# A change to a kernel

A Trainium2 kernel in Tile for eight cores. Each change is traced through the code before it is run; then its result is given, and at the end why.

## The inputs

From the reference program:

~~~python
kernel_name = 'mk_flamingo_gated_d1_seqx_r4_1186a5'
~~~

The reference program's inputs, by name, type and shape, before any split over the cores:

~~~text
x: bfloat16 [32, 256, 256]
ctx_2048: bfloat16 [32, 77, 512]
g_xattn: bfloat16 [1]
g_ffn: bfloat16 [1]
L0_xattn_Wq: bfloat16 [256, 1024]
L0_xattn_Wkv: bfloat16 [512, 2048]
L0_xattn_null_kv: bfloat16 [2, 64]
L0_xattn_Wout: bfloat16 [1024, 256]
L0_xattn_ln_scale: bfloat16 [256]
L0_xattn_ln_bias: bfloat16 [256]
L0_ffn_Wr: bfloat16 [256, 32]
L0_ffn_br: bfloat16 [32]
L0_ffn_Wg_s: bfloat16 [256, 128]
L0_ffn_bg_s: bfloat16 [128]
L0_ffn_Wu_s: bfloat16 [256, 128]
L0_ffn_bu_s: bfloat16 [128]
L0_ffn_Wd_s: bfloat16 [128, 256]
L0_ffn_bd_s: bfloat16 [256]
L0_ffn_Wg: bfloat16 [32, 256, 128]
L0_ffn_bg: bfloat16 [32, 128]
L0_ffn_Wu: bfloat16 [32, 256, 128]
L0_ffn_bu: bfloat16 [32, 128]
L0_ffn_Wd: bfloat16 [32, 128, 256]
L0_ffn_bd: bfloat16 [32, 256]
~~~

## The kernel

This version passes the check below.

~~~python
import concourse.bass as bass
import concourse.tile as tile
from concourse import mybir
from concourse.kernels.custom_comms.mesh import tile_mesh_allgather_device
BF = mybir.dt.bfloat16
F32 = mybir.dt.float32
ALU = mybir.AluOpType
ACTF = mybir.ActivationFunctionType
AX = mybir.AxisListType
def input_shard_spec():
    ax = ("core_a", "core_b", "hbm")
    return {"x": (ax, None, None), "ctx_2048": (ax, None, None)}
def kernel(tc, ins, outs):
    nc = tc.nc
    ins = {k: v[tuple(slice(None) for _ in v.shape)] for k, v in ins.items()}
    out = outs[0][:, :, :]
    NB, J = 4, 78
    with (
        tc.sbuf_pool(name="per", bufs=1) as per,
        tc.sbuf_pool(name="rot", bufs=2) as rot,
        tc.psum_pool(name="ps", bufs=1) as ps,
        tc.tile_pool(name="dr", bufs=1, space=bass.MemoryType.DRAM) as dr,
    ):
        pel = [None]
        def MM(*a, **k):
            r = nc.tensor.matmul(*a, **k)
            pel[0] = r.ins
            return r
        def TR(**k):
            r = nc.tensor.transpose(**k)
            pel[0] = r.ins
            return r
        class Rec:
            def __init__(self, eng):
                self.eng, self.ins = eng, None
            def __getattr__(self, name):
                f = getattr(self.eng, name)
                def run(*a, **k):
                    r = f(*a, **k)
                    self.ins = r.ins
                    return r
                return run
        dve = Rec(nc.vector)
        NBUF = {"w": 3, "a": 2, "x": 1, "y0": 1, "y1": 1}
        rings = {"w": [0, ["w"]], "a": [0, ["a", "y0", "a", "y1", "x"]]}
        marks = set()
        def P(ring, shape, dt, name):
            r = rings[ring]
            tag = r[1][r[0] % len(r[1])]
            r[0] += 1
            return ps.tile(shape, dt, tag=tag, bufs=NBUF[tag], name=name)
        def W(shape, dt=F32, name="w"):
            return P("w", shape, dt, name)
        def A(shape, dt=F32, name="a"):
            return P("a", shape, dt, name)
        cx = per.tile([77, 4, 512], BF, tag="cx", name="cx")
        cv = ins["ctx_2048"].rearrange("b m c -> m b c")
        nc.sync.dma_start(out=cx[:, :, 0:256], in_=cv[:, :, 0:256])
        nc.sync.dma_start(out=cx[:, :, 256:512], in_=cv[:, :, 256:512])
        nkt = per.tile([128, 1], BF, name="nkt")
        nkd = ins["L0_xattn_null_kv"].rearrange("t (d o) -> t d o", o=1)
        nc.scalar.dma_start(out=nkt[0:64, :], in_=nkd[0])
        nc.scalar.dma_start(out=nkt[64:128, :], in_=nkd[0])
        xs = per.tile([128, 8, 256], BF, name="xs")
        xv = ins["x"].rearrange("b (s p) d -> p (b s) d", p=128)
        wkv = per.tile([128, 4, 2048], BF, tag="wkv", name="wkv")
        wkv_d = ins["L0_xattn_Wkv"].rearrange("(k p) f -> p k f", p=128)
        nc.sync.dma_start(out=wkv[:, :, 0:256], in_=wkv_d[:, :, 0:256])
        nc.sync.dma_start(out=xs[:, 0:2], in_=xv[:, 0:2])
        nc.sync.dma_start(out=wkv[:, :, 256:512], in_=wkv_d[:, :, 256:512])
        nc.sync.dma_start(out=wkv[:, :, 512:1024], in_=wkv_d[:, :, 512:1024])
        nc.sync.dma_start(out=xs[:, 2:8], in_=xv[:, 2:8])
        wq = per.tile([128, 2, 1024], BF, name="wq")
        nc.sync.dma_start(out=wq[:], in_=ins["L0_xattn_Wq"].rearrange("(k p) f -> p k f", p=128))
        V = per.tile([J, NB, 16, 65], BF, name="V")
        nc.gpsimd.memset(V[:, :, :, 64:65], 1.0)
        nvd = ins["L0_xattn_null_kv"][1:2, :].unsqueeze(1).to_broadcast([1, 64, 64])
        nc.sync.dma_start(out=wkv[:, :, 1024:1536], in_=wkv_d[:, :, 1024:1536])
        nc.sync.dma_start(out=wkv[:, :, 1536:2048], in_=wkv_d[:, :, 1536:2048])
        nc.sync.dma_start(out=V[77:78, :, :, 0:64].rearrange("p b h d -> p (b h) d"), in_=nvd)
        wo = per.tile([128, 8, 256], BF, name="wo")
        nc.sync.dma_start(out=wo[:], in_=ins["L0_xattn_Wout"].rearrange("(k p) f -> p k f", p=128))
        gg = per.tile([128, 2], BF, name="gg")
        nc.sync.dma_start(out=gg[:, 0:1], in_=ins["g_xattn"].unsqueeze(0).to_broadcast([128, 1]))
        nc.sync.dma_start(out=gg[:, 1:2], in_=ins["g_ffn"].unsqueeze(0).to_broadcast([128, 1]))
        lsb = per.tile([128, 2, 256], BF, name="lsb")
        nc.sync.dma_start(out=lsb[:, 0, :], in_=ins["L0_xattn_ln_scale"].unsqueeze(0).to_broadcast([128, 256]))
        nc.sync.dma_start(out=lsb[:, 1, :], in_=ins["L0_xattn_ln_bias"].unsqueeze(0).to_broadcast([128, 256]))
        brb = per.tile([128, 32], BF, name="brb")
        nc.sync.dma_start(out=brb[:], in_=ins["L0_ffn_br"].unsqueeze(0).to_broadcast([128, 32]))
        wr = per.tile([128, 2, 32], BF, name="wr")
        nc.sync.dma_start(out=wr[:], in_=ins["L0_ffn_Wr"].rearrange("(p k) e -> p k e", k=2))
        bias_n = per.tile([66, 128], BF, name="bias_n")
        nc.sync.dma_start(out=bias_n[0:32, :], in_=ins["L0_ffn_bg"])
        nc.sync.dma_start(out=bias_n[32:33, :], in_=ins["L0_ffn_bg_s"].unsqueeze(0))
        nc.sync.dma_start(out=bias_n[33:65, :], in_=ins["L0_ffn_bu"])
        nc.sync.dma_start(out=bias_n[65:66, :], in_=ins["L0_ffn_bu_s"].unsqueeze(0))
        wg = per.tile([128, 33, 2, 128], BF, name="wg")
        wu = per.tile([128, 33, 2, 128], BF, name="wu")
        wd = per.tile([128, 33, 256], BF, name="wd")
        nc.sync.dma_start(out=wg[:, 32], in_=ins["L0_ffn_Wg_s"].rearrange("(p k) i -> p k i", k=2))
        nc.sync.dma_start(out=wu[:, 32], in_=ins["L0_ffn_Wu_s"].rearrange("(p k) i -> p k i", k=2))
        nc.sync.dma_start(out=wd[:, 32], in_=ins["L0_ffn_Wd_s"])
        bda = per.tile([33, 256], BF, name="bda")
        nc.sync.dma_start(out=bda[0:32, :], in_=ins["L0_ffn_bd"])
        nc.sync.dma_start(out=bda[32:33, :], in_=ins["L0_ffn_bd_s"].unsqueeze(0))
        for s in range(0, 32, 8):
            nc.sync.dma_start(out=wg[:, s:s + 8], in_=ins["L0_ffn_Wg"][s:s + 8].rearrange("e (p k) i -> p e k i", k=2))
            nc.sync.dma_start(out=wu[:, s:s + 8], in_=ins["L0_ffn_Wu"][s:s + 8].rearrange("e (p k) i -> p e k i", k=2))
            nc.sync.dma_start(out=wd[:, s:s + 8], in_=ins["L0_ffn_Wd"][s:s + 8].rearrange("e i h -> i e h"))
        zero = per.tile([128, 512], BF, name="zero")
        dve.memset(zero[:], 0.0)
        warm = W([128, 512], name="warm")
        for _ in range(8):
            MM(warm[:], lhsT=zero[:, 0:128], rhs=zero[:], start=True, stop=True)
        ident = per.tile([128, 128], BF, name="ident")
        dve.memset(ident[:], 0.0)
        nc.gpsimd.affine_select(out=ident[:], in_=ident[:], compare_op=ALU.not_equal, fill=1.0,
                                base=0, pattern=[[-1, 128]], channel_multiplier=1)
        mhalf = per.tile([128, 2], F32, name="mhalf")
        dve.memset(mhalf[:], -0.5)
        wT = per.tile([33, 1024], BF, name="wT")
        wdram = dr.tile([32, 1024], BF, name="wdram")
        xnT = per.tile([128, 2, 1024], BF, name="xnT")
        x1 = per.tile([128, 8, 256], F32, name="x1")
        cT = per.tile([128, 4, NB * 77], BF, name="cT")
        kT = per.tile([128, 8, NB, J], BF, name="kT")
        sel = per.tile([128, 8, J], BF, name="sel")
        mwide = per.tile([128, 8, 128], BF, name="mwide")
        bgu = per.tile([128, 66], F32, name="bgu")
        bgh = per.tile([128, 33], F32, name="bgh")
        tg = per.tile([128, 2], F32, name="tg")
        ls2 = per.tile([128, 256], F32, name="ls2")
        lb2 = per.tile([128, 256], F32, name="lb2")
        dve.memset(sel[:], 0.0)
        dve.memset(mwide[:], 0.0)
        dve.memset(wT[32:33, :], 1.0)
        def const1():
            for base in (0, -64):
                nc.gpsimd.affine_select(out=sel[:], in_=sel[:], compare_op=ALU.not_equal, fill=-1.0,
                                        base=base, pattern=[[-1, 8], [0, J]], channel_multiplier=1)
        def const2():
            nc.scalar.activation(out=tg[:], in_=gg[:], func=ACTF.Tanh)
            dve.tensor_scalar(out=ls2[:], in0=lsb[:, 0, :], scalar1=tg[:, 0:1], scalar2=None, op0=ALU.mult)
            dve.tensor_scalar(out=lb2[:], in0=lsb[:, 1, :], scalar1=tg[:, 0:1], scalar2=None, op0=ALU.mult)
        def biasT():
            pb = A([128, 66], BF, name="pb")
            TR(out=pb[:], in_=bias_n[:], identity=ident[0:66, 0:66])
            dve.tensor_copy(out=bgu[:], in_=pb[:])
            dve.tensor_scalar(out=bgh[:], in0=pb[:, 0:33], scalar1=0.5, scalar2=None, op0=ALU.mult)
        pows = [None]
        def ln_stats(src, n, eps, tag):
            st = rot.tile([128, n, 6], F32, tag=tag + "st", name="st")
            mv = rot.tile([128, n, 2], F32, tag=tag + "mv", name="mv", bufs=4)
            rs = rot.tile([128, n], F32, tag=tag + "rs", name="rs", bufs=4)
            for i, s in enumerate(src):
                dve.bn_stats(out=st[:, i, :], in_=s)
                dve.bn_aggr(out=mv[:, i, :], in_=st[:, i, :])
            nc.gpsimd.tensor_scalar(out=rs[:], in0=mv[:, :, 1], scalar1=float(eps), scalar2=None, op0=ALU.add)
            pows[0] = nc.gpsimd.tensor_tensor(out=rs[:], in0=rs[:], in1=mhalf[:, 0:n], op=ALU.pow)
            return mv, rs
        def ln1_stats(b):
            with tc.issue_after(dve.ins):
                ln1_stats_(b)
        def ln1_stats_(b):
            mv, rs = ln_stats([xs[:, 2 * b + i, :] for i in range(2)], 2, 1e-5, "l1")
            xn = rot.tile([128, 2, 256], BF, tag="xn", name="xn", bufs=4)
            for i in range(2):
                dve.tensor_scalar(out=xn[:, i, :], in0=xs[:, 2 * b + i, :], scalar1=mv[:, i, 0:1],
                                        scalar2=rs[:, i:i + 1], op0=ALU.subtract, op1=ALU.mult)
            xns[b] = xn
        xns = {}
        def ln1(b):
            xn = xns[b]
            pt = W([128, 2, 256], BF, name="pt")
            with tc.issue_after(pel[0]):
                for i in range(2):
                    for k in range(2):
                        TR(out=pt[:, k, i * 128:(i + 1) * 128], in_=xn[:, i, k * 128:(k + 1) * 128],
                           identity=ident[:])
            dve.tensor_copy(out=xnT[:, :, b * 256:(b + 1) * 256], in_=pt[:])
        def ctxT():
            dve.tensor_copy(out=kT[:, :, :, 77], in_=nkt[:].unsqueeze(2).to_broadcast([128, 8, NB]))
            for kk in range(2):
                pc = W([128, 2, NB, 78], BF, name="pc")
                for k in range(2):
                    for b in range(NB):
                        c0 = (2 * kk + k) * 128
                        TR(out=pc[:, k, b, 0:77], in_=cx[:, b, c0:c0 + 128], identity=ident[0:77, 0:77])
                nc.scalar.copy(out=cT[:, 2 * kk:2 * kk + 2].rearrange("p k (b j) -> p (k b) j", j=77),
                               in_=pc[:, :, :, 0:77].rearrange("p k b j -> p (k b) j"))
        def kproj(m):
            pk = W([128, NB, 77], name="pk")
            for k in range(4):
                mm = MM(pk[:].rearrange("p b j -> p (b j)"), lhsT=wkv[:, k, m * 128:(m + 1) * 128],
                                 rhs=cT[:, k], start=k == 0, stop=k == 3)
            nc.scalar.copy(out=kT[:, m, :, 0:77], in_=pk[:])
            return mm
        def vproj0(hh):
            pv = W([77, 512], name="pv")
            for k in range(4):
                MM(pv[:], lhsT=cT[:, k, 0:77], rhs=wkv[:, k, 1024 + hh * 512:1024 + (hh + 1) * 512],
                                 start=k == 0, stop=k == 3)
            nc.scalar.copy(out=V[0:77, 0, hh * 8:(hh + 1) * 8, 0:64], in_=pv[:].rearrange("p (h d) -> p h d", h=8))
        def vproj(c, hh):
            r0, nr = c * 128, (128, 103)[c]
            pv = W([128, 512], name="pv")
            for k in range(4):
                MM(pv[0:nr, :], lhsT=cT[:, k, 77 + r0:77 + r0 + nr],
                                 rhs=wkv[:, k, 1024 + hh * 512:1024 + (hh + 1) * 512], start=k == 0, stop=k == 3)
            vs = rot.tile([128, 512], BF, tag="vs", name="vs")
            nc.scalar.copy(out=vs[0:nr, :], in_=pv[0:nr, :])
            for b in range(1, 4):
                lo, hi = max(r0, (b - 1) * 77), min(r0 + nr, b * 77)
                if lo < hi:
                    nc.sync.dma_start(out=V[lo - (b - 1) * 77:hi - (b - 1) * 77, b, hh * 8:(hh + 1) * 8, 0:64],
                                      in_=vs[lo - r0:hi - r0, :].rearrange("p (h d) -> p h d", h=8))
        qTs = {}
        def qproj(b, j):
            if j == 0:
                qTs[b] = rot.tile([128, 8, 256], BF, tag="qT", name="qT", bufs=3)
            pq = A([128, 2, 256], name="pq")
            for i in range(2):
                m = 2 * j + i
                for k in range(2):
                    MM(pq[:, i, :], lhsT=wq[:, k, m * 128:(m + 1) * 128],
                                     rhs=xnT[:, k, b * 256:(b + 1) * 256], start=k == 0, stop=k == 1)
            nc.scalar.mul(out=qTs[b][:, 2 * j:2 * j + 2, :], in_=pq[:], mul=0.125)
        def attn(b):
            for j in range(4):
                qproj(b, j)
                yield
            qT = qTs[b]
            mT = rot.tile([128, 256], BF, tag="mT", name="mT")
            for tt in range(2):
                t = 2 * b + tt
                for q in range(2):
                    ss = [A([128, 4, J], name="s%d" % o) for o in range(2)]
                    for i in range(4):
                        p = 4 * q + i
                        for o in range(2):
                            MM(ss[o][:, i, :], lhsT=qT[64 * o:64 * o + 64, p, tt * 128:(tt + 1) * 128],
                                             rhs=kT[64 * o:64 * o + 64, p, b, :], start=True, stop=True)
                    for o in range(2):
                        dve.reduce_max(out=mwide[:, t, 64 * o + 4 * q:64 * o + 4 * q + 4], in_=ss[o][:], axis=AX.X)
                    yield
            pm = A([128, 256], BF, name="pm")
            with tc.issue_after(pel[0]):
                for tt in range(2):
                    TR(out=pm[:, tt * 128:(tt + 1) * 128], in_=mwide[:, 2 * b + tt, :], identity=ident[:])
            dve.tensor_copy(out=mT[:], in_=pm[:])
            yield
            eT = rot.tile([J, 8, 2, 256], BF, tag="eT", name="eT")
            for q in range(4):
                ss = [A([J, 512], name="sT%d" % o) for o in range(2)]
                for i in range(2):
                    p = 2 * q + i
                    for o in range(2):
                        MM(ss[o][:, i * 256:(i + 1) * 256], lhsT=kT[64 * o:64 * o + 64, p, b, :],
                                         rhs=qT[64 * o:64 * o + 64, p, :], start=True, stop=False)
                    for o in range(2):
                        MM(ss[o][:, i * 256:(i + 1) * 256], lhsT=sel[64 * o:64 * o + 64, p, :],
                                         rhs=mT[64 * o:64 * o + 64, :], start=False, stop=True)
                for o in range(2):
                    act_chain(nc.scalar.activation, out=eT[:, 2 * q:2 * q + 2, o, :],
                              in_=ss[o][:].rearrange("p (i t) -> p i t", i=2), func=ACTF.Exp)
            marks.add(b)
            yield
            obs = []
            with tc.issue_after(pows[0].ins):
                for t in (2 * b, 2 * b + 1):
                    nc.gpsimd.tensor_tensor(out=x1[:, t, :], in0=xs[:, t, :], in1=lb2[:], op=ALU.add)
            for tt in range(2):
                ob = rot.tile([128, 16, 64], BF, tag="ob", name="ob")
                obs.append(ob)
                for h0, g in ((0, 6), (6, 6), (12, 4)):
                    po = A([128, g, 65], name="po")
                    for i in range(g):
                        h = h0 + i
                        MM(po[:, i, :], lhsT=eT[:, h // 2, h % 2, tt * 128:(tt + 1) * 128],
                                         rhs=V[:, b, h, :], start=True, stop=True)
                    rr = rot.tile([128, g], F32, tag="rr%d" % g, name="rr")
                    dve.reciprocal(out=rr[:], in_=po[:, :, 64])
                    dve.tensor_tensor(out=ob[:, h0:h0 + g, :], in0=po[:, :, 0:64],
                                            in1=rr[:].unsqueeze(2).to_broadcast([128, g, 64]), op=ALU.mult)
                    yield
            oTs = []
            for tt in range(2):
                pt = A([128, 8, 128], BF, name="pt2")
                obf = obs[tt][:].rearrange("p h d -> p (h d)")
                for k in range(8):
                    TR(out=pt[:, k, :], in_=obf[:, k * 128:(k + 1) * 128], identity=ident[:])
                oT = rot.tile([128, 8, 128], BF, tag="oT", name="oT")
                nc.scalar.copy(out=oT[:], in_=pt[:])
                oTs.append(oT)
                yield
            x2 = rot.tile([128, 2, 256], BF, tag="x2", name="x2")
            for tt in range(2):
                t = 2 * b + tt
                px = A([128, 256], name="px")
                for k in range(8):
                    MM(px[:], lhsT=oTs[tt][:, k, :], rhs=wo[:, k, :], start=k == 0, stop=k == 7)
                mv, rs = ln_stats([px[:]], 1, 1e-6, "lo")
                tmp = rot.tile([128, 256], F32, tag="tmp", name="tmp")
                dve.scalar_tensor_tensor(out=tmp[:], in0=px[:], scalar=mv[:, 0, 0:1], in1=ls2[:],
                                               op0=ALU.subtract, op1=ALU.mult)
                dve.scalar_tensor_tensor(out=x1[:, t, :], in0=tmp[:], scalar=rs[:, 0:1], in1=x1[:, t, :],
                                               op0=ALU.mult, op1=ALU.add)
                yield
            mv, rs = ln_stats([x1[:, 2 * b + i, :] for i in range(2)], 2, 1e-5, "l2")
            for tt in range(2):
                t = 2 * b + tt
                dve.tensor_scalar(out=x2[:, tt, :], in0=x1[:, t, :], scalar1=mv[:, tt, 0:1], scalar2=rs[:, tt:tt + 1],
                                        op0=ALU.subtract, op1=ALU.mult)
            yield
            p2 = A([128, 2, 256], BF, name="p2")
            with tc.issue_after(pel[0]):
                for tt in range(2):
                    for k in range(2):
                        TR(out=p2[:, k, tt * 128:(tt + 1) * 128], in_=x2[:, tt, k::2], identity=ident[:])
            dve.tensor_copy(out=x2T[:, :, b * 256:(b + 1) * 256], in_=p2[:])
            yield
            pl = A([128, 2, 32], name="pl")
            with tc.issue_after(pel[0]):
                for tt in range(2):
                    t = 2 * b + tt
                    for k in range(2):
                        MM(pl[:, tt, :], lhsT=x2T[:, k, t * 128:(t + 1) * 128], rhs=wr[:, k, :],
                                         start=k == 0, stop=k == 1)
            lg = rot.tile([128, 2, 32], F32, tag="lg", name="lg")
            dve.tensor_tensor(out=lg[:], in0=pl[:], in1=brb[:].unsqueeze(1).to_broadcast([128, 2, 32]), op=ALU.add)
            af = rot.tile([128, 2, 32], F32, tag="af", name="af")
            nc.scalar.activation(out=lg[:], in_=lg[:], func=ACTF.Tanh, scale=0.5)
            dve.tensor_scalar(out=af[:], in0=lg[:], scalar1=0.5, scalar2=0.5, op0=ALU.mult, op1=ALU.add)
            m8 = rot.tile([128, 2, 8], F32, tag="m8", name="m8")
            rp = rot.tile([128, 2, 32], F32, tag="rp", name="rp")
            sm = rot.tile([128, 2], F32, tag="sm", name="sm")
            for tt in range(2):
                dve.max(out=m8[:, tt, :], in_=af[:, tt, :])
                dve.match_replace(out=rp[:, tt, :], in_to_replace=m8[:, tt, :], in_values=af[:, tt, :], imm_value=0.0)
            dve.reduce_sum(out=sm[:], in_=m8[:], axis=AX.X)
            dve.tensor_scalar(out=sm[:], in0=sm[:], scalar1=1e-9, scalar2=None, op0=ALU.add)
            dve.reciprocal(out=sm[:], in_=sm[:])
            dve.tensor_tensor(out=af[:], in0=af[:], in1=rp[:], op=ALU.subtract)
            wb = rot.tile([128, 2, 32], BF, tag="wb", name="wb")
            dve.tensor_tensor(out=wb[:], in0=af[:], in1=sm[:].unsqueeze(2).to_broadcast([128, 2, 32]), op=ALU.mult)
            yield
            pw = A([32, 256], BF, name="pw")
            with tc.issue_after(pel[0]):
                for tt in range(2):
                    TR(out=pw[:, tt * 128:(tt + 1) * 128], in_=wb[:, tt, :], identity=ident[:])
            dve.tensor_copy(out=wT[0:32, b * 256:(b + 1) * 256], in_=pw[:])
            nc.sync.dma_start(out=wdram[:, b * 256:(b + 1) * 256], in_=wT[0:32, b * 256:(b + 1) * 256])
            yield
        last_act = [None]
        tanh_form = [False]
        ffn_on = [False]
        NHEAD = 8
        def act_chain(f, **kw):
            if last_act[0] is None:
                r = f(**kw)
            else:
                with tc.issue_after(last_act[0]):
                    r = f(**kw)
            last_act[0] = r.ins
        def ffn_pair(bs):
            head = [32] + list(range(NHEAD))
            items = [(e, bs[:1]) for e in head] + [(e, bs) for e in range(NHEAD, 32)] + [(e, bs[1:]) for e in head]
            ys = {}
            pend = []
            def down(e, bl, h):
                for c, b in enumerate(bl):
                    first = b not in ys
                    if first:
                        ys[b] = ps.tile([128, 2, 256], F32, tag="y%d" % (b % 2), bufs=1, name="y")
                    for t in range(2):
                        MM(ys[b][:, t, :], lhsT=h[:, (2 * c + t) * 128:(2 * c + t + 1) * 128], rhs=wd[:, e, :],
                           start=first and t == 0, stop=False, skip_group_check=True)
            def finish(b):
                y = ys[b]
                of = rot.tile([128, 2, 256], BF, tag="of", name="of")
                for t in range(2):
                    MM(y[:, t, :], lhsT=wT[:, (2 * b + t) * 128:(2 * b + t + 1) * 128], rhs=bda[:],
                       start=False, stop=t == 1, skip_group_check=True)
                for t in range(2):
                    dve.scalar_tensor_tensor(out=of[:, t, :], in0=y[:, t, :], scalar=tg[:, 1:2],
                                             in1=x1[:, 2 * b + t, :], op0=ALU.mult, op1=ALU.add)
                ev = rot.tile([128, 8, 512], BF, tag="eT", name="ev")
                tile_mesh_allgather_device(tc, ev[:], of[:].rearrange("p t d -> p (t d)"),
                                           "R P F -> S P R F", replica_groups=[list(range(8))])
                ov = out.rearrange("(r c) (s p) d -> r p c s d", r=8, p=128)
                for r in range(8):
                    nc.sync.dma_start(out=ov[r, :, b], in_=ev[:, r].rearrange("p (t d) -> p t d", t=2))
            for n, (e, bl) in enumerate(items):
                T, t0 = 256 * len(bl), 256 * bl[0]
                if e < 32 and e % 4 == 0:
                    wbc = rot.tile([128, 4, 512], BF, tag="wbc", name="wbc", bufs=4)
                    nc.sync.dma_start(out=wbc[:, :, 0:T],
                                      in_=wdram[e:e + 4, t0:t0 + T].unsqueeze(0).to_broadcast([128, 4, T]))
                if len(bl) == 1:
                    gu = W([128, 2, 256], name="gu")
                    g, u = gu[:, 0, :], gu[:, 1, :]
                else:
                    g, u = W([128, 512], name="g")[:], W([128, 512], name="u")[:]
                for w_, p_ in ((wg, g), (wu, u)):
                    for k in range(2):
                        MM(p_, lhsT=w_[:, e, k, :], rhs=x2T[:, k, t0:t0 + T], start=k == 0, stop=k == 1)
                gb = rot.tile([128, 512], BF, tag="gb", name="gb", bufs=3)
                h1 = rot.tile([128, 512], BF, tag="h1", name="h1", bufs=4)
                tform = tanh_form[0]
                if tform:
                    th = rot.tile([128, 512], F32, tag="th", name="th", bufs=2)
                    act_chain(nc.scalar.activation, out=gb[:, 0:T], in_=g, func=ACTF.Identity, bias=bgh[:, e:e + 1], scale=0.5)
                    act_chain(nc.scalar.activation, out=th[:, 0:T], in_=g, func=ACTF.Tanh, bias=bgh[:, e:e + 1], scale=0.5)
                else:
                    act_chain(nc.scalar.activation, out=gb[:, 0:T], in_=g, func=ACTF.Silu, bias=bgu[:, e:e + 1])
                dve.scalar_tensor_tensor(out=h1[:, 0:T], in0=u, scalar=bgu[:, 33 + e:34 + e], in1=gb[:, 0:T],
                                         op0=ALU.add, op1=ALU.mult)
                h = h1
                if tform:
                    h = rot.tile([128, 512], BF, tag="h2", name="h2", bufs=2)
                    dve.scalar_tensor_tensor(out=h[:, 0:T], in0=th[:, 0:T], scalar=1.0, in1=h1[:, 0:T],
                                             op0=ALU.add, op1=ALU.mult)
                if e < 32:
                    hw = rot.tile([128, 512], BF, tag="h", name="h", bufs=5)
                    eng = nc.gpsimd if n % 2 == 0 or tform else dve
                    eng.tensor_tensor(out=hw[:, 0:T], in0=h[:, 0:T], in1=wbc[:, e % 4, 0:T], op=ALU.mult)
                    h = hw
                pend.append((e, bl, h))
                if len(pend) > 3:
                    down(*pend.pop(0))
                if n == len(items) - len(head) + 3:
                    finish(bs[0])
                yield
            for q in pend:
                down(*q)
            finish(bs[1])
            yield
        def ffn_last(b):
            t0 = b * 256
            hs = rot.tile([128, 512], BF, tag="hs", name="hs", bufs=1)
            hk = [per.tile([128, 16, 512], BF, tag="wkv", name="hk")]
            hk += [rot.tile([128, 8, 512], BF, tag="eT", name="hk") for _ in range(2)]
            ys = {}
            order = [32] + list(range(32))
            def hsel(e):
                if e == 32:
                    return hs[:]
                return hk[0][:, e, :] if e < 16 else hk[e // 8 - 1][:, e % 8, :]
            def down(e, t):
                MM(ys[t], lhsT=hsel(e)[:, t * 128:(t + 1) * 128], rhs=wd[:, e, :],
                   start=e == 32, stop=False)
            def bias(t):
                MM(ys[t], lhsT=wT[:, t0 + t * 128:t0 + (t + 1) * 128], rhs=bda[:], start=False, stop=True)
            def finish(t):
                of = rot.tile([128, 256], BF, tag="ofl", name="ofl")
                dve.scalar_tensor_tensor(out=of[:], in0=ys[t], scalar=tg[:, 1:2], in1=x1[:, 2 * b + t, :],
                                         op0=ALU.mult, op1=ALU.add)
                if t < 3:
                    ev = rot.tile([128, 8, 256], BF, tag="qT", name="evl", bufs=3)
                else:
                    ev = per.tile([128, 8, 256], BF, tag="cx", name="evl")
                tile_mesh_allgather_device(tc, ev[:], of[:], "R P F -> S P R F", replica_groups=[list(range(8))])
                ov = out.rearrange("(r c) (s p) d -> c s p r d", r=8, p=128)
                for r in range(0, 8, 2):
                    nc.sync.dma_start(out=ov[b + t // 2, t % 2, :, r:r + 2], in_=ev[:, r:r + 2])
            yl = ps.tile([128, 256], F32, tag="y0", bufs=1, name="yl")
            ys[0] = yl[:]
            pend = []
            for n, e in enumerate(order):
                if e < 32 and e % 4 == 0:
                    wbc = rot.tile([128, 4, 512], BF, tag="wbc", name="wbc", bufs=4)
                    nc.sync.dma_start(out=wbc[:], in_=wdram[e:e + 4, t0:t0 + 512].unsqueeze(0).to_broadcast([128, 4, 512]))
                g, u = W([128, 512], name="g"), W([128, 512], name="u")
                for p_, w_ in ((g, wg), (u, wu)):
                    for k in range(2):
                        MM(p_[:], lhsT=w_[:, e, k, :], rhs=x2T[:, k, t0:t0 + 512], start=k == 0, stop=k == 1)
                gb = rot.tile([128, 512], BF, tag="gb", name="gb", bufs=3)
                act_chain(nc.scalar.activation, out=gb[:], in_=g[:], func=ACTF.Silu, bias=bgu[:, e:e + 1])
                h1 = hs if e == 32 else rot.tile([128, 512], BF, tag="h1", name="h1", bufs=4)
                dve.scalar_tensor_tensor(out=h1[:], in0=u[:], scalar=bgu[:, 33 + e:34 + e], in1=gb[:],
                                         op0=ALU.add, op1=ALU.mult)
                if e < 32:
                    eng = nc.gpsimd if e % 2 == 1 and e < 30 else dve
                    eng.tensor_tensor(out=hsel(e), in0=h1[:], in1=wbc[:, e % 4, :], op=ALU.mult)
                pend.append(e)
                if len(pend) > 3:
                    e = pend.pop(0)
                    down(e, 0)
                yield
            for e in pend:
                down(e, 0)
            bias(0)
            finish(0)
            for t, tag in ((1, "y1"), (2, "x"), (3, "y0")):
                yl = ps.tile([128, 256], F32, tag=tag, bufs=1, name="yl")
                ys[t] = yl[:]
                for e in order:
                    down(e, t)
                bias(t)
                finish(t)
            yield
        def seq(*gens):
            for g in gens:
                yield from g
        def call(f, *a):
            f(*a)
            yield
        def merge(a, b, na, nb_):
            live = [a, b]
            while live:
                for g, n in ((a, na), (b, nb_)):
                    if g in live:
                        for _ in range(n):
                            if next(g, "end") == "end":
                                live.remove(g)
                                break
        def hp(g, off):
            while True:
                with tc.high_priority(off):
                    if next(g, "end") == "end":
                        return
                yield
        def zipped(a, b, na, nb_):
            while True:
                for _ in range(na):
                    if next(a, "end") == "end":
                        return
                take(b, nb_)
        def take(g, n):
            for _ in range(n):
                if next(g, "end") == "end":
                    return
        ctxT()
        kproj(0)
        kproj(1)
        ln1_stats(0)
        const1()
        for m in range(2, 8):
            kproj(m)
            if m == 5:
                ln1(0)
        for b in range(1, 4):
            ln1_stats(b)
        x2T = per.tile([128, 2, 1024], BF, tag="cx", name="x2T")
        a0, a1, a2, a3 = attn(0), attn(1), attn(2), attn(3)
        take(a0, 4)
        h0, h1 = hp(a0, 150), a1
        fill = [call(vproj0, 0), call(vproj0, 1), call(const2), call(ln1, 1), call(vproj, 0, 0), call(vproj, 0, 1)]
        for f in fill:
            take(h0, 1)
            take(f, 1)
        for _ in range(5):
            take(h0, 1)
            take(h1, 1)
        take(call(biasT), 1)
        for _ in range(4):
            take(h0, 1)
            take(h1, 1)
        take(call(vproj, 1, 0), 1)
        take(h0, 1)
        take(h1, 1)
        take(call(vproj, 1, 1), 1)
        while 1 not in marks:
            take(h1, 1)
        take(h0, 1)
        take(h1, 1)
        take(call(ln1, 2), 1)
        take(h0, 1)
        take(h1, 1)
        take(call(ln1, 3), 1)
        take(h0, 9)
        rings["a"] = [0, ["a", "y1", "a", "x"]]
        r1 = hp(h1, 150)
        f = ffn_pair([0, 1])
        n = 0
        while next(r1, "end") != "end":
            take(r1, 0)
            if n < NHEAD + 1:
                take(f, 1)
            else:
                take(a2, 1)
            n += 1
        rings["a"] = [0, ["a", "a", "x"]]
        ffn_on[0] = True
        merge(f, hp(seq(a2, a3), 150), 2, 3)
        rings["w"] = [0, ["w", "a", "w", "x", "a", "w"]]
        take(ffn_last(2), 99)
~~~

## The check

Each version is built for the chip and then run in the instruction-level simulator with its race detector on. The run must end, and the outputs must be finite and agree with the reference within bounds. A version can fail by a data race, a semaphore race, a deadlock, NaN or inf, wrong values, a read of memory that it has not written, or a refusal by the build. The simulator fills memory that was never written with NaN and refuses most reads of bytes that still belong to an earlier tile. Tile gives a tile its slot at its first write; tiles of one tag take their slots in the order in which the code first writes them, while other ready work may be reordered; a deadlock over slots is found when the kernel is built. The race detector takes semaphore waits and drains, with what follows from them, as order. Queue order serves between TensorE's matmuls and transposes, except in the row-tile case below; on another engine it does not order a compute instruction's write after an earlier compute instruction's read, whatever the distance. It also counts as data races, when nothing orders them, two engines on one PSUM bank and 32-partition quadrant, reads included; two matmuls from different row tiles of one tiling mode into one bank and quadrant; and two Pool instructions in which different Q7 cores both read or both write the same 16 partitions, the cores being counted from each operand's start partition. A wait on an engine's compute instruction covers its earlier compute instructions. Most reads of SBUF or PSUM bytes last written under another tensor's name are refused, padding included.

## Change 1, to the kernel above

~~~diff
--- before.py
+++ after.py
@@ -363,6 +363,11 @@
                 with tc.issue_after(last_act[0]):
                     r = f(**kw)
             last_act[0] = r.ins
+        wpre = {}
+        def load_wbc_last(g4):
+            wbc = rot.tile([128, 4, 512], BF, tag="wbc", name="wbc", bufs=4)
+            nc.sync.dma_start(out=wbc[:], in_=wdram[4 * g4:4 * g4 + 4, 512:1024].unsqueeze(0).to_broadcast([128, 4, 512]))
+            wpre[g4] = wbc
         def ffn_pair(bs):
             head = [32] + list(range(NHEAD))
             items = [(e, bs[:1]) for e in head] + [(e, bs) for e in range(NHEAD, 32)] + [(e, bs[1:]) for e in head]
@@ -431,6 +436,9 @@
                     down(*pend.pop(0))
                 if n == len(items) - len(head) + 3:
                     finish(bs[0])
+                if n == len(items) - 5:
+                    for g4 in range(2):
+                        load_wbc_last(g4)
                 yield
             for q in pend:
                 down(*q)
@@ -469,8 +477,9 @@
             pend = []
             for n, e in enumerate(order):
                 if e < 32 and e % 4 == 0:
-                    wbc = rot.tile([128, 4, 512], BF, tag="wbc", name="wbc", bufs=4)
-                    nc.sync.dma_start(out=wbc[:], in_=wdram[e:e + 4, t0:t0 + 512].unsqueeze(0).to_broadcast([128, 4, 512]))
+                    if e // 4 not in wpre:
+                        load_wbc_last(e // 4)
+                    wbc = wpre[e // 4]
                 g, u = W([128, 512], name="g"), W([128, 512], name="u")
                 for p_, w_ in ((g, wg), (u, wu)):
                     for k in range(2):
~~~

### Trace

1. The hunks, in order.
   - Hunk 1 adds the dict `wpre` and `load_wbc_last(g4)`. It takes a `wbc` tile (tag `wbc`, 4 slots) and fills it by a sync DMA from `wdram[4*g4:4*g4+4, 512:1024]`.
   - Hunk 2, in `ffn_pair`, calls it for `g4` 0 and 1 when `n == len(items) - 5`, before the `yield`.
   - Hunk 3, in `ffn_last`, replaces the in-place load by a lookup in `wpre`, loading only absent groups.

2. Shapes and indices. `ffn_last(2)` has `t0 = 512`, so its old source was `wdram[e:e+4, 512:1024]`. With `e = 4*g4` the new source is the same, broadcast to [128, 4, 512] bf16, which is the tile's shape. Groups 0 to 7 cover rows 0 to 31 of the [32, 1024] tensor. The reads `wbc[:, e % 4, :]` keep their meaning. The DMA is DRAM to SBUF on the sync queue without cast, and a source may repeat. Operand form closes.

3. Slots of `wbc`. `items` has 9 + 24 + 9 = 42 entries, so the calls fall at n = 37. The last head is n = 33 (e = 32), 34 (e = 0), 35, 36, 37 (e = 3), 38 (e = 4), up to 41 (e = 7). Head loads occur at n = 34 (e = 0) and n = 38 (e = 4). The order of first writes is: head e = 0, prefetch 0, prefetch 1, head e = 4, then `ffn_last` group 2, and so on.
   - Could a slot deadlock follow? Four slots hold those four tiles. Group 2, traced at e = 8 of `ffn_last`, takes the slot of head e = 0, whose reads end at n = 37. Group 3 takes that of head e = 4, last read at n = 41. Group 4 takes that of prefetch 0, last read at `ffn_last` e = 3. Every release lies earlier in the code than the load needing it.
   - At n = 37 the two prefetches take slots from the tiles of joint entries e = 24 and e = 28 or older, whose readers are earlier entries. No cycle appears here.

4. Who has written `wdram[0:8, 512:1024]` when the prefetch is traced? The only writer is the end of `attn(b)`:
   `nc.sync.dma_start(out=wdram[:, b * 256:(b + 1) * 256], in_=wT[0:32, b * 256:(b + 1) * 256])`.
   Columns 512:768 come from `attn(2)` and 768:1024 from `attn(3)`. Tile derives dependencies from accesses in traced order, so the generators' interleaving decides whether the load waits for the writes.

5. Yields of one `attn`. The `qproj` loop gives 4. The `tt`/`q` loop gives 4 (8 in all). After `mT` comes 9, and after `marks.add(b)` comes 10. Six `po` groups reach 16. Two `oT` reach 18 and two `px` reach 20. After `x2` comes 21, after `x2T` 22, after `wb` 23. The segment holding `pw`, `wT` and the `wdram` DMA ends at yield 24. A 25th `next` returns the end. The write is therefore in call 24.

6. Position of `a1` before its `r1` loop. `h1` gets 5 calls in `for _ in range(5)`, 4 in the next loop, and 1 after `vproj, 1, 0`, making 10. Call 10 runs `marks.add(1)`, so `while 1 not in marks` runs no trip. One call precedes `ln1, 2` and one precedes `ln1, 3`, making 12. Calls 13 to 24 remain, so the loop `while next(r1, "end") != "end"` makes 12 trips, n = 0 to 11. With `NHEAD + 1 = 9`, trips 0 to 8 advance `f`, and trips 9, 10 and 11 advance `a2`. On leaving, `f` has traced its entries 0 to 8 and `a2` stands at yield 3.

7. The merge: `merge(f, hp(seq(a2, a3), 150), 2, 3)` gives `f` two steps and then the sequence three, per round. `hp` yields once per inner yield, and `seq` goes from the end of `a2` to the first segment of `a3` within one `next`.
   - Round 1: `f` traces n = 9 and 10; `a2` reaches yield 6.
   - Round 7: `f` traces n = 21 and 22; 21 sequence yields are then done, so `a2` is at yield 24 and columns 512:768 have been written.
   - Round 14: `f` traces n = 35 and 36; 42 sequence yields are done, which is `a2` complete plus `a3` at yield 21.
   - Round 15: `f` traces n = 37 first, then n = 38. Only after that do sequence yields 43, 44 and 45 run, which are `a3` yields 22, 23 and 24.

8. Is the write of columns 768:1024 before the prefetch? It is in `a3` segment 24, sequence step 45, the last act of round 15. The prefetch is in the first act of that round. At that point `attn(3)` has just produced `x2`; its router, `pw` and `wT[0:32, 768:1024]` are not yet traced. The load of `wdram[0:8, 512:1024]` thus precedes the only write of half its columns.

9. Could scheduling rescue it? The later DMA to the same DRAM bytes is a write after a read. Tile tracks that dependency, so the write waits for the prefetch even though `hp` gives the `attn` segments priority. The new arrangement fixes the wrong order rather than leaving it to chance. As the pair is ordered, it is not a data race.

10. What the bytes hold. `wdram` comes from pool `dr` with `bufs=1` and one tile, and nothing else writes it. Rows 0:8, columns 768:1024 are never-written memory at the read. Would the values be used? Group 0 is used at e = 0 to 3 of `ffn_last` and group 1 at e = 4 to 7, over all 512 tokens: `eng.tensor_tensor(out=hsel(e), in0=h1[:], in1=wbc[:, e % 4, :], op=ALU.mult)`. Columns 256:512 of `wbc` are the unwritten half. If the read itself were let through, the NaN fill would spread through `hsel` into `ys[2]` and `ys[3]`, and so into the output.

11. Remaining places. Groups 2 to 7 are loaded inside `ffn_last`, traced after the merge ends and so after `a3`; those reads follow their writes. The two existing loads of `ffn_pair` read columns 0:512, written by `a0` and `a1` before entry 9, and by `a0` alone for the first head. Those close.

12. Weighing. Slots, shapes and engine rules close. The prefetch at n = 37 comes one merge round too early, three segments of `attn(3)` short, and reads 256 columns of `wdram` never written. This is certain on every schedule. The forecast is a failure by a read of unwritten memory; the same fault could instead be reported as NaN on the way, since unwritten bytes carry NaN.

Verdict before the run: it reads memory that it has not written, or goes out of bounds (chance of passing: 3 in 100).

### Result

The version produced NaN or inf.

~~~text
concourse.bass_interp.WorkerFailure: Worker process crashed during simulation: 1 (exit code 1), 2 (exit code 1), 3 (exit code 1), 4 (exit code 1), 5 (exit code 1), 6 (exit code 1), 7 (exit code 1), 8 (exit code 1)
Worker 1 raised bass_rust.NonfiniteError: wdram_182 has 131072 nan elements, 50%
(The other workers' errors are in this exception's `raised`, and on stderr.)
~~~

## Trying a fix

Steps 8 and 10 found this fault. The message's 131072 nan elements, 50%, are half of the 128 * 4 * 512 that one prefetch reads from `wdram`: columns 768:1024. The prefetch must follow sequence yield 45, so n = 39 is its first correct entry.

~~~diff
--- before.py
+++ after.py
@@ -437,5 +437,5 @@
                 if n == len(items) - len(head) + 3:
                     finish(bs[0])
-                if n == len(items) - 5:
+                if n == len(items) - 3:
                     for g4 in range(2):
                         load_wbc_last(g4)
~~~

Entry 39 opens round 16, after `attn(3)` has traced its `wdram` write, so both loads depend on written bytes and still precede `ffn_last`. The head load of e = 4 at n = 38 now comes first; the prefetches take the slots of joint entries e = 24 and e = 28, whose readers are traced by n = 32. Groups 2 and 3 take the two head slots. The remaining risk is a changed schedule or queue order exposing something else, which weighs little. Chance of passing: 91 in 100.

The patched version passed the check.

The pass confirms that tracing both loads at n = 39, after sequence yield 45, gives them written bytes; the patched version was not run on a chip. The patch cures the fault and gives up two entries of the prefetch's lead. It rests on the merge ratio 2 to 3, so a changed step count could bring the fault back. `load_wbc_last` also fixes columns `512:1024`, where `ffn_last` has `t0`.

## Why change 1 failed

One rule decides the case. Tile orders accesses as they are traced, so a load traced before the only write of its bytes does not wait for that write. The kernel before the change was protected because it loaded inside `ffn_last`, after the merge.

On a chip (not run) the harm is real: the traced order makes the write follow the read, so stale DRAM bytes would weight experts 0 to 7 for the tokens of b = 3.

The trace in hindsight. The failure and its cause were forecast rightly, though the verdict named the class of unwritten reads and the run reported NaN. Steps 5 to 8 decided it, and their counts hold. Step 10 had already named NaN through unwritten bytes.

Step 3 is imprecise, saved only by its words "or older", where it says the prefetches take slots "of joint entries e = 24 and e = 28 or older". In the failing version the tiles are first written in the order 0, 4, 8, 12, 16, 20, 24, 28, 0, prefetch 0, prefetch 1, so over four slots the prefetches take those of e = 20 and e = 24. Only in the patched version, where the head load of e = 4 comes first, are they e = 24 and e = 28. The deadlock conclusion stands for both.

Step 11 is false in "two existing loads of `ffn_pair`". There is one load statement, run ten times; its columns are as stated.

To carry over. When a load is hoisted into one of several interleaved generators, count the yields of the generator that writes its source, and confirm that the write of every column read is traced before the load.
